# A change to a kernel

A Trainium2 kernel in raw Bass. Each change is traced through the code before it is run; then its result is given, and at the end why.

## The inputs

From the reference program:

~~~python
kernel_name = 'mk_cond_seq_d2_seqx_r4_2fb039'
~~~

The reference program's inputs, by name, type and shape:

~~~text
x: float32 [32, 256, 256]
cond_1024: float32 [32, 256]
L0_cond_norm1_w: float32 [256]
L0_cond_film1_w: float32 [256, 512]
L0_cond_film1_b: float32 [512]
L0_cond_q_w: float32 [256, 256]
L0_cond_q_b: float32 [256]
L0_cond_k_w: float32 [256, 256]
L0_cond_k_b: float32 [256]
L0_cond_v_w: float32 [256, 256]
L0_cond_v_b: float32 [256]
L0_cond_proj_w: float32 [256, 256]
L0_cond_proj_b: float32 [256]
L0_cond_norm2_w: float32 [256]
L0_cond_film2_w: float32 [256, 512]
L0_cond_film2_b: float32 [512]
L0_cond_mlp_w1: float32 [256, 1024]
L0_cond_mlp_b1: float32 [1024]
L0_cond_mlp_w2: float32 [1024, 256]
L0_cond_mlp_b2: float32 [256]
L1_cond_w_ada: float32 [256, 1536]
L1_cond_b_ada: float32 [1536]
L1_cond_w_qkv: float32 [256, 768]
L1_cond_w_proj: float32 [256, 256]
L1_cond_b_proj: float32 [256]
L1_cond_w_mlp1: float32 [256, 1024]
L1_cond_b_mlp1: float32 [1024]
L1_cond_w_mlp2: float32 [1024, 256]
L1_cond_b_mlp2: float32 [256]
~~~

## The kernel

This version passes the check below. Parts that the changes do not touch are left out, as marked.

~~~python
from contextlib import ExitStack
import concourse.bass as bass
from concourse import mybir
from concourse.alu_op_type import AluOpType as ALU
F32 = mybir.dt.float32
F32R = mybir.dt.float32r
ACT = mybir.ActivationFunctionType
AX = mybir.AxisListType.X
P = 128
EPS = 1e-6
UNROLL = 2
PEEL = 10
# ... lines 13 to 51 left out
def build(nc, a, out, mod_dram):
    NB, S, D = a["x"].shape
# ... lines 54 to 58 left out
    root, semaphores, events = ExitStack(), ExitStack(), {}
    def allocator(stack, prefix):
# ... lines 61 to 64 left out
        def sem(name):
            return semaphores.enter_context(nc.semaphore(prefix + name))
        def event(name, per=1):
# ... lines 68 to 71 left out
            else:
                events[name] = Event(semaphores.enter_context(nc.semaphore("e_" + name)), per)
            return events[name]
        return sb, ps, sem, event
    with semaphores, root:
        sb, ps, sem, event = allocator(root, "")
# ... lines 78 to 90 left out
        class Weight:
            def __init__(self, sb, sem, name, view):
# ... lines 93 to 97 left out
                self.s_read = sem(name + "_read") if name != "w2" else None
            def place(self, sb):
                self.hi = sb("wt_" + self.name + "_hi", [P, self.t * self.N], F32R)
                self.lo = sb("wt_" + self.name + "_lo", [P, self.t * self.N], F32R)
# ... lines 102 to 106 left out
            def emit_hi(self, eng, part=0, parts=1):
# ... lines 108 to 110 left out
                eng.activation(self.hi[:, c], self.raw[:, c], ACT.Copy).then_inc(self.s_hi, 1)
            def emit_lo(self, eng, part=0, parts=1, readers=0):
# ... lines 113 to 117 left out
                eng.tensor_tensor(self.lo[:, c], self.raw[:, c], self.hi[:, c].bitcast(F32), ALU.subtract).then_inc(self.s_lo, 1)
            def part(self, k, c0, n):
                return self.hi[:, k * self.N + c0:k * self.N + c0 + n], self.lo[:, k * self.N + c0:k * self.N + c0 + n]
# ... lines 121 to 143 left out
        def run_tasks(eng, order, tasks, before=lambda name, b: None, once=(), first=0, taken=()):
# ... lines 145 to 153 left out
        class NormBuffers:
            def __init__(self, name):
# ... lines 156 to 161 left out
                self.xhat = sb(name + "xhat", [P, TH * D])
                self.hi = [sb(f"{name}h_hi{u}", [P, KT * S], F32R) for u in range(UNROLL)]
                self.lo = [sb(f"{name}h_lo{u}", [P, KT * S], F32R) for u in range(UNROLL)]
        attention_norm, mlp_norm = NormBuffers("a_"), NormBuffers("m_")
        class Norm:
            def __init__(self, buffers, event, rms, scale, bank, reader, centred=False):
                self.rms, self.scale, self.bank, self.reader = rms, scale, bank, reader
                self.stat, self.mv, self.var, self.msq, self.rstd, self.xhat, self.hi, self.lo = (
                    buffers.stat, buffers.mv, buffers.var, buffers.msq, buffers.rstd, buffers.xhat, buffers.hi, buffers.lo)
# ... lines 171 to 175 left out
                self.e_xhat = event(n + "xhat")
                self.e_xc = event(n + "xc") if centred else None
                self.e_T = event(n + "T")
                self.e_hi = event(n + "hhi")
                self.e_lo = event(n + "hlo")
            def stats(self, eng, b, x_in=None):
# ... lines 182 to 202 left out
            def root(self, eng, b):
# ... lines 204 to 206 left out
            def normalize(self, eng, b):
                self.e_rstd.wait(eng, b)
                self.e_T.wait(eng, b.back(1))
                if eng is nc.gpsimd:
                    for h in range(TH):
                        mean = self.mv[:, 2 * h:2 * h + 1].broadcast_to([P, D])
                        ins = eng.tensor_tensor(self.xhat[:, h * D:(h + 1) * D], x_at(b)[:, h], mean, ALU.subtract)
                    self.e_xc.by(ins)
                    self.e_xc.wait(eng, b)
                    for h in range(TH):
                        o = self.xhat[:, h * D:(h + 1) * D]
# ... lines 218 to 220 left out
                for h in range(TH):
                    r = self.rstd[:, h:h + 1]
                    o = self.xhat[:, h * D:(h + 1) * D]
# ... lines 224 to 231 left out
            def transpose(self, eng, b, bank=None):
                bank = self.bank if bank is None else bank
                self.e_xhat.wait(eng, b)
                for t in range(KT):
                    for h in range(TH):
                        ins = eng.transpose(bank[:, t * S + h * P:t * S + (h + 1) * P],
                                            self.xhat[:, h * D + t * P:h * D + (t + 1) * P], ident[:, :])
                self.e_T.by(ins)
            def evac_hi(self, eng, b, bank=None):
# ... lines 241 to 244 left out
                for t in range(KT):
                    ins = eng.activation(self.hi[b.par][:, t * S:(t + 1) * S], bank[:, t * S:(t + 1) * S],
                                         ACT.Copy, scale=per_seq(self.scale, t, b))
                self.e_hi.by(ins)
            def evac_lo(self, eng, b, bank=None):
                bank = self.bank if bank is None else bank
                self.e_hi.wait(eng, b)
                for t in range(KT):
                    c = slice(t * S, (t + 1) * S)
                    ins = eng.scalar_tensor_tensor(out=self.lo[b.par][:, c], in0=bank[:, c],
                                                   scalar=per_seq(self.scale, t, b),
                                                   in1=self.hi[b.par][:, c].bitcast(F32),
                                                   op0=ALU.mult, op1=ALU.subtract)
                self.e_lo.by(ins)
            def tokens(self, b, t, h=None):
                c = slice(t * S, (t + 1) * S) if h is None else slice(t * S + h * P, t * S + (h + 1) * P)
                return self.hi[b.par][:, c], self.lo[b.par][:, c]
        def phase_l0_attention(mlp):
            with ExitStack() as st:
# ... lines 264 to 290 left out
                def add_bias(eng, bank, slot, dst, b, lo, norm_w):
                    for t in range(KT):
                        src, o = bank[:, (slot + t) * NB:(slot + t + 1) * NB], dst[:, t * NB:(t + 1) * NB]
                        if norm_w is None:
                            ins = eng.tensor_scalar(o, src, b[:, lo + t:lo + t + 1], None, ALU.add)
                        else:
                            ins = eng.tensor_scalar(o, src, b[:, lo + t:lo + t + 1], norm_w[:, t:t + 1], ALU.add, ALU.mult)
                    return ins
                with ExitStack() as pre:
# ... lines 300 to 309 left out
                    s_cond, s_f1, s_b1, s_id, s_T, s_cT, s_e, s_fix = (
                        psem(n) for n in ("cond", "f1", "b1", "id", "T", "cT", "e", "fix"))
# ... lines 312 to 317 left out
                    with nc.Block() as blk:
# ... lines 319 to 347 left out
                        def _(eng):
# ... lines 349 to 354 left out
                            for g, lo in enumerate((2 * D, 5 * D)):
                                eng.dma_start(b_gate[:, g * D:(g + 1) * D],
                                              a["L1_cond_b_ada"][lo:lo + D].partition_broadcast(NB)).then_inc(s_late, 16)
# ... lines 358 to 448 left out
                def gate_products(eng):
                    eng.wait_ge(s_fix2, 4)
                    for g, lo in enumerate((2 * D, 5 * D)):
                        for t in range(KT):
                            m = eng.matmul(pmod[0:NB, g * D:(g + 1) * D], actT[:, t * NB:(t + 1) * NB],
                                           w_ada[:, t * 6 * D + lo:t * 6 * D + lo + D], start=t == 0, stop=t == KT - 1)
# ... lines 455 to 462 left out
                LATE_DVE = {"modulation": 56, "gate sums": 16 * 4 + 8, "mlp bias": 16 * 7 + 8} | {
                    f"w1 lo{n}": 16 * (6 + n) + 13.5 for n in range(4)}
                LATE_ACT = {f"w1 hi{n}": 16 * (5 + n) + 12 for n in range(4)} | {f"w2 hi{n}": 16 * (5 + n) + 15 for n in range(4)}
                LATE_POOL = {f"w2 lo{n}": 16 * (6 + n) + 7 for n in range(4)}
                LATE_SP = {"ada": 0, "late loads": 48}
                NEXT_PE = {"B T": 541}
                NEXT_ACT = {"B hi": 546}
                NEXT_DVE = {"B stats": 523, "B xhat": 536.5, "B lo": 547}
                NEXT_POOL = {"B root": 527}
                def late_modulation(eng):
                    eng.wait_ge(s_late, 16 * 5)
                    for b, lo in ((b_film2, 0), (b_ada, 2), (b_ada, 8)):
                        eng.tensor_scalar(b[:, lo:lo + 2], b[:, lo:lo + 2], 1.0, None, ALU.add).then_inc(s_fix2, 1)
                    eng.wait_ge(s_fix2, 3)
                    eng.wait_ge(s_mod, 2)
                    for slot, (dst, b, lo, norm_w) in enumerate((
# ... lines 479 to 481 left out
                        ins = add_bias(eng, pmod, 2 * slot, dst, b, lo, norm_w)
# ... lines 483 to 500 left out
                T_PE = {"T": 22, "S": 39, "AV": 58, "q": 30, "v": 33, "pT": 52.5}
                T_ACT = {"xhat": 9.5, "hi_h": 23.5, "hi_q": 33.5, "hi_v": 37, "exp": 45, "hi_p": 54.5}
                T_DVE = {"stats": 0.5, "lo_h": 25.5, "lo_q": 35.5, "lo_v": 38, "max": 43.5, "lo_p": 55, "res": 62}
                T_POOL = {"root": 3, "xb": 50}
                T_SP = {"row": 30}
                EARLY = 0
                def tensor(eng):
# ... lines 508 to 553 left out
                    run_tasks(eng, schedule(EARLY, T_PE, LATE_PE, NEXT_PE), {
                        "B T": lambda b: heads["B"].norm.transpose(eng, b),
                        "film2": lambda b: film2_products(eng), "ada0": lambda b: ada_products(eng, (0, 1, 2, 3), 4),
                        "ada1": lambda b: ada_products(eng, (6, 7, 8, 9), 8), "gates": lambda b: gate_products(eng),
                        "T": transpose_x, "q": q_proj, "v": v_proj, "S": scores,
                        "mlp shift": lambda b: mlp_shift(eng),
                        "pT": transpose_p, "AV": attend}, once=LATE_PE | NEXT_PE)
                def scalar(eng):
# ... lines 562 to 580 left out
                    late = {f"w{w + 1} hi{n}": lambda b, w=w, n=n: mlp.w[w].emit_hi(eng, n, 4) for w in range(2) for n in range(4)}
                    run_tasks(eng, schedule(EARLY, T_ACT, LATE_ACT, NEXT_ACT), late | {
                        "B hi": lambda b: heads["B"].norm.evac_hi(eng, b),
                        "xhat": lambda b: norm.normalize(eng, b), "hi_h": lambda b: norm.evac_hi(eng, b),
                        "hi_q": hi_q,
                        "hi_v": lambda b: hi_plain(b, "v", bV, v_hi[b.par], e_v, UNROLL), "exp": exp,
                        "hi_p": lambda b: hi_plain(b, "p", bPT, pT_hi, e_pT, 1)}, once=LATE_ACT | NEXT_ACT)
                def vector(eng):
# ... lines 589 to 595 left out
                    def lo_plain(b, name, bk, hi, lo):
                        e_hi[name].wait(eng, b)
                        e_lo[name].by(eng.tensor_tensor(lo[:, :], bk[:, :], hi[:, :].bitcast(F32), ALU.subtract))
# ... lines 599 to 615 left out
                    late = {f"w1 lo{n}": lambda b, n=n: mlp.w[0].emit_lo(eng, n, 4, 1) for n in range(4)}
                    run_tasks(eng, schedule(EARLY, T_DVE, LATE_DVE, NEXT_DVE), late | {
                        "B stats": lambda b: heads["B"].norm.stats(eng, b),
                        "B xhat": lambda b: heads["B"].norm.normalize(eng, b),
                        "B lo": lambda b: heads["B"].norm.evac_lo(eng, b),
                        "modulation": lambda b: late_modulation(eng), "gate sums": lambda b: gate_sums(eng),
                        "mlp bias": lambda b: mlp.add_biases(eng, pmod, 0),
                        "stats": lambda b: norm.stats(eng, b, x_in), "lo_h": lambda b: norm.evac_lo(eng, b),
                        "lo_q": low_q,
                        "lo_v": lambda b: lo_plain(b, "v", bV, v_hi[b.par], v_lo[b.par]), "max": maximum,
                        "lo_p": lambda b: lo_plain(b, "p", bPT, pT_hi, pT_lo), "res": residual},
                              once=LATE_DVE | NEXT_DVE)
                def gpsimd(eng):
# ... lines 629 to 635 left out
                    late = {f"w2 lo{n}": lambda b, n=n: mlp.w[1].emit_lo(eng, n, 4) for n in range(4)}
                    run_tasks(eng, schedule(EARLY, T_POOL, LATE_POOL, NEXT_POOL), late | {
                        "B root": lambda b: heads["B"].norm.root(eng, b), "root": lambda b: norm.root(eng, b), "xb": add_bias},
                              once=LATE_POOL | NEXT_POOL)
# ... lines 640 to 691 left out
        def phase_mlp(mlp, prep, prev):
            l1 = mlp.layer == 1
            with ExitStack() as st:
# ... lines 695 to 700 left out
                w1, w2 = mlp.w
                bias1 = mlp.bias1
                if l1:
                    w2.place(sb)
                    w2.place_raw(sb)
# ... lines 706 to 730 left out
                def down(eng, b, u):
                    if not b.exists(NB):
                        return
                    if l1 and b.reg is None and b.off == 0:
                        eng.wait_ge(w2.s_lo, u + 1)
# ... lines 736 to 740 left out
                    for h in range(TH):
                        for d in range(2):
                            c = slice(d * S + h * P, d * S + (h + 1) * P)
                            ins = mm3(eng, obank[b.par][:, h * D:(h + 1) * D],
                                      [((g_hi[u][:, c], g_lo[u][:, c]), w2.part(2 * u + d, 0, D))],
# ... lines 746 to 822 left out
                def vector(eng):
                    def it(i):
# ... lines 825 to 828 left out
                        if f.exists(NB):
                            norm.stats(eng, f)
# ... lines 831 to 864 left out
                def gpsimd(eng):
                    def it(i):
                        last = i.off if not l1 and i.reg is None else None
                        if i.exists(NB):
                            norm.root(eng, i)
# ... lines 870 to 898 left out
                phase.norm, phase.e_res, phase.head_bank, phase.w2 = norm, e_res, head_bank, w2
# ... lines 900 to 902 left out
        class L1Prep:
# ... lines 904 to 969 left out
            def scalar(self, eng, i):
                if i == 3:
                    for n in "qk":
                        w = self.w[n]
                        eng.wait_ge(w.s_in, 1)
                        eng.activation(w.hi[:, :], w.raw[:, :], ACT.Copy).then_inc(w.s_hi, 1)
# ... lines 976 to 992 left out
                if i == 4:
                    eng.wait_ge(self.w["v"].s_read, 1)
                    eng.tensor_copy(self.cv[:, :], self.psum[:, self.COL["v"]:self.COL["v"] + KT * NB]).then_inc(self.s_cv, 1)
                    for n in "qk":
                        eng.wait_ge(self.w[n].s_read, 1)
                        ins = eng.tensor_copy(self.bias[n][:, :], self.psum[:, self.COL[n]:self.COL[n] + KT * NB])
                    ins.then_inc(self.s_cv, 1)
                    for n in "qk":
                        self.w[n].emit_lo(eng, readers=1)
                if i == 5:
                    eng.wait_ge(self.s_b, 16)
                    eng.wait_ge(self.w["proj"].s_read, 1)
                    eng.tensor_tensor(self.brow[:, :], self.psum[0:NB, self.PROJ_COL:self.PROJ_COL + D], self.brow[:, :], ALU.add)\
                       .then_inc(self.s_g, 1)
                    eng.wait_ge(self.s_g, 1)
                    eng.tensor_tensor(self.brow[:, :], gates[:, 0:D], self.brow[:, :], ALU.mult).then_inc(self.s_g, 1)
                    self.w["v"].emit_lo(eng, readers=1)
                    self.w["proj"].emit_lo(eng, readers=1)
                if i == 6:
                    self.mlp.add_biases(eng, self.psum, self.MLP_COL)
                    m = self.mlp
                    eng.wait_ge(m.s_b, 32)
                    eng.tensor_tensor(m.b2row[:, :], gates[:, D:2 * D], m.b2row[:, :], ALU.mult).then_inc(m.s_g, 1)
            def gpsimd(self, eng, i):
                if i >= 6 and i < 10:
                    self.mlp.w[0].emit_lo(eng, i - 6, 4, 1)
        def phase_l1_attention(prep, prev):
            with ExitStack() as st:
                sb, ps, sem, event = allocator(st, "C_")
                spair, stpair = bank_pairs[:2]
                ybank, misc = banks[4], banks[5:8]
                NT = NH // 2
                HALF = P // 2
                SLOT_ROWS, ROW_MAX, MAX_STEP = 4, 3, 32
                assert NH * CH == D and SLOT_ROWS * CH == HALF
                Q_SLOTS, K_SLOTS = ("hi", "hi", "lo"), ("lo", "hi", "hi")
                Q_DMAS, K_DMAS = 1 + len(Q_SLOTS), len(K_SLOTS)
                kx, qs = [None, None], [None, None]
                for u in range(UNROLL):
                    kx[u], qs[u] = sb(f"kx{u}", [P, NT * S], F32R), sb(f"qs{u}", [P, NT * S], F32R)
                    if u == 0:
                        qk = {n: sb(n, [P, KT * S], F32R) for n in ("q_hi", "q_lo", "k_hi", "k_lo")}
                NP = 4
                probs = [sb(f"probs{i}", [P, 2 * TH * S]) for i in range(NP)]
                s_m, s_kx, s_pad = sem("m"), sem("kx"), sem("pad")
                w_qk = {n: (prep.w[n].hi, prep.w[n].lo) for n in "qk"}
                vaug = [sb(f"vaug{u}", [P, TH * NH * 32]) for u in range(UNROLL)]
                negmax = [sb(f"negmax{w}", [P, TH * 8]) for w in range(2)]
                msplit = [sb(f"msplit{w}", [P, TH * 16]) for w in range(2)]
                mrow = [sb(f"mrow{w}", [16, S], F32R) for w in range(2)]
                ysb = [sb(f"ysb{w}", [P, 2 * S]) for w in range(2)]
                yrec = sb("yrec", [P, NH])
                ytok = sb("ytok", [P, TH * D])
                y_f, y_hi, y_lo = sb("y_f", [P, KT * S]), sb("y_hi", [P, KT * S], F32R), sb("y_lo", [P, KT * S], F32R)
                gbc = [sb(f"gbc{u}", [P, 2 * D]) for u in range(UNROLL)]
                tmp = sb("tmp", [P, TH * D])
                e_q, e_k, e_v, e_y2, e_pr = (event(n) for n in ("q", "k", "v", "y2", "pr"))
                e_hiq, e_hik, e_loq, e_lok, e_vev = (event(n) for n in ("hi_q", "hi_k", "lo_q", "lo_k", "hi_v"))
                s_qd, s_kd, s_md = ([[sem(f"{n}{w}{u}") for u in range(UNROLL)] for w in range(2)] for n in ("qd", "kd", "md"))
                e_s, e_st = event("s", NH), event("st", NH)
                e_max, e_exp = event("max", NT), event("exp", NT)
                e_mhi, e_mlo, e_mT, e_mrow = (event(n, 2) for n in ("mhi", "mlo", "mT", "mrow"))
                e_av = event("av", 4)
                e_ysb, e_y1, e_yrec, e_ytok = (event(n, 2) for n in ("ysb", "y1", "yrec", "ytok"))
                e_yf, e_yhi, e_ylo = event("yf"), event("yhi"), event("ylo")
                e_xb, e_tmp, e_res = event("xb"), event("tmp"), event("res")
                s_gin = [sem(f"gin{u}") for u in range(UNROLL)]
                scl = 1.0 / CH
                PAIRS = range(NT)
                T_PE = {"T": 0.39, "q": 5.79, "k": 9.20, "S0": 19.86, "S1": 23.32, "S2": 24.33, "S3": 25.58, "S4": 28.26,
                        "v": 29.29, "M0": 29.61, "S5": 29.92, "S6": 32.40, "S7": 34.64, "ST0": 35.40, "ST1": 36.05,
                        "M1": 38.49, "ST2": 39.37, "AV0": 40.05, "ST3": 41.12, "ST4": 41.60, "AV1": 42.52, "ST5": 44.60,
                        "ST6": 46.46, "Y1a": 46.57, "ST7": 48.41, "AV2": 48.80, "AV3": 51.54, "Y1b": 53.19, "Y2": 57.19,
                        "PR": 63.70}
                T_ACT = {"hi_h": 0.00, "hi_q": 6.62, "hi_k": 9.42, "mc0": 27.12, "vout": 27.97, "exp0": 32.35,
                         "exp1": 32.97, "mc1": 34.51, "exp2": 34.98, "exp3": 39.01, "exp4": 41.38, "Y0": 41.93,
                         "exp5": 42.32, "exp6": 44.20, "exp7": 45.99, "Y1": 48.47, "hi_y": 56.55}
                T_DVE = {"stats": 1.05, "lo_h": 13.37, "lo_q": 18.31, "lo_k": 22.52, "max0": 30.35, "max1": 32.44,
                         "max2": 33.51, "max3": 34.55, "ms0": 34.96, "max4": 37.07, "max5": 38.54, "max6": 39.74,
                         "max7": 42.63, "ms1": 45.97, "nY1a": 55.02, "nY1b": 63.94, "out": 71.75}
# ... lines 1073 to 1085 stand in the diff
                pe_order = schedule(0, T_PE)
                ring = [(k, n) for k, n in pe_order if n in BANK]
                def mbank(name):
                    return misc[BANK[name]]
                done = {"q": e_q, "k": e_k}
                done_hi, done_lo = {"q": e_hiq, "k": e_hik}, {"q": e_loq, "k": e_lok}
                head_bank = misc[1]
                norm = Norm(attention_norm, event, False, scale1a, mbank("T"), (e_v, 1), centred=True)
                freed = {"M0": (e_mrow, 1), "M1": (e_mrow, 2), "v": (e_vev, 1), "Y1a": (e_ytok, 1), "Y1b": (e_ytok, 2),
                         "T": (norm.e_lo, 1), "Y2": (e_yf, 1), "q": (e_loq, 1), "k": (e_lok, 1), "PR": (e_tmp, 1)}
                def bank_free(eng, name, b):
                    mine = [(k, n) for k, n in ring if BANK[n] == BANK[name]]
                    at = [n for _, n in mine].index(name)
                    i = Seq(b.reg, b.off + mine[at][0])
                    while not i.before_first():
                        at -= 1
                        if at < 0:
                            at, i = len(mine) - 1, i.back(1)
                        k, prev = mine[at]
                        if i.back(k).exists(NB):
                            ev, count = freed[prev]
                            ev.wait(eng, i.back(k), count)
                            return
                def qk_cm(eng, b, name, bank=None):
                    bank = mbank(name) if bank is None else bank
                    norm.e_lo.wait(eng, b)
                    w_hi, w_lo = w_qk[name]
                    for t in range(KT):
                        c = [slice(k * D + t * P, k * D + (t + 1) * P) for k in range(KT)]
                        ins = mm3(eng, bank[:, t * S:(t + 1) * S],
                                  [((w_hi[:, c[k]], w_lo[:, c[k]]), norm.tokens(b, k)) for k in range(KT)])
                    done[name].by(ins)
                def hi_bias(eng, b, name, bank=None):
                    bank = mbank(name) if bank is None else bank
                    landed, dmas = (s_qd, Q_DMAS) if name == "q" else (s_kd, K_DMAS)
                    prev_b = b.back(1)
                    if not prev_b.before_first():
                        for w in range(2):
                            eng.wait_ge(landed[w][prev_b.par], (prev_b.pair + 1) * dmas * 16)
                    done[name].wait(eng, b)
                    for t in range(KT):
                        c = slice(t * S, (t + 1) * S)
                        ins = eng.activation(qk[name + "_hi"][:, c], bank[:, c], ACT.Identity, bias=per_seq(prep.bias[name], t, b))
                    done_hi[name].by(ins)
                def lo_bias(eng, b, name, bank=None):
                    bank = mbank(name) if bank is None else bank
                    done_hi[name].wait(eng, b)
                    for t in range(KT):
                        c = slice(t * S, (t + 1) * S)
                        ins = eng.scalar_tensor_tensor(out=qk[name + "_lo"][:, c], in0=bank[:, c],
                                                       scalar=per_seq(prep.bias[name], t, b),
                                                       in1=qk[name + "_hi"][:, c].bitcast(F32), op0=ALU.add, op1=ALU.subtract)
                    done_lo[name].by(ins)
                def init_stacks(eng, u):
                    eng.activation(qs[u][:, :], zero_col[:, 0:1].broadcast_to([P, NT * S]), ACT.Copy)
                    eng.activation(kx[u][:, :], one_rows[:, 0:1].broadcast_to([P, NT * S]), ACT.Copy).then_inc(s_kx, 1)
                def half(stacked, b, w, first):
                    step = SLOT_ROWS if first < ROW_MAX else MAX_STEP
                    return stacked[b.par][first::step, 4 * w * S:(4 * w + 4) * S].bitcast(F32)\
                        .rearrange("p (t n) -> p t n", t=4)
                def clear(eng, b, w):
                    if b.reg is None and b.off < UNROLL:
                        eng.wait_ge(s_kx, b.off + 1)
                    else:
                        e_st.wait(eng, b.back(UNROLL), 8 * w + 8)
                    eng.dma_start(half(qs, b, w, ROW_MAX), zrow.unsqueeze(1).broadcast_to([4, 4, S]))\
                       .then_inc(s_qd[w][b.par], 16)
                def place(eng, b, w, name):
                    stacked, slots, landed = (qs, Q_SLOTS, s_qd) if name == "q" else (kx, K_SLOTS, s_kd)
                    done_lo[name].wait(eng, b)
                    for slot, part in enumerate(slots):
                        eng.dma_start(half(stacked, b, w, slot), qk[f"{name}_{part}"][:, w * S:(w + 1) * S].bitcast(F32))\
                           .then_inc(landed[w][b.par], 16)
                def head_stats(eng):
                    prep.finished(eng)
                    eng.tensor_reduce(one_rows[:, :], ident[:, ROW_MAX::MAX_STEP], AX, ALU.add).then_inc(s_m, 1)
                    norm.stats(eng, FIRST)
                def head_xhat(eng):
                    eng.memset(zero_col[:, :], 0.0).then_inc(s_m, 1)
                    eng.wait_ge(s_m, 2)
                    eng.memset(zrow, 0.0).then_inc(s_m, 1)
                    eng.wait_ge(s_m, 3)
                    norm.root(eng, FIRST)
# ... lines 1169 to 1198 left out
                def tensor(eng):
# ... lines 1200 to 1277 left out
                    tasks = {"T": lambda b: norm.transpose(eng, b),
# ... lines 1279 to 1287 left out
                    def before(name, b):
                        if name in BANK:
                            bank_free(eng, name, b)
                        if b.reg is None and (name, b.off) == ("T", 1):
# ... lines 1292 to 1303 left out
                    tasks |= {"D T": d_T, "D T1": d_T1}
# ... lines 1305 to 1307 left out
                    run_tasks(eng, schedule(0, T_PE, NEXT_PE), tasks, before, once=NEXT_PE, first=1)
                def scalar(eng):
# ... lines 1310 to 1346 left out
                    def d_w2(b, n):
                        e_st.wait(eng, Seq(None, NB - 2), NH)
                        heads["D"].w2.emit_hi(eng, n, 4)
# ... lines 1350 to 1352 left out
                    tasks |= {"D hi": lambda b: heads["D"].norm.evac_hi(eng, FIRST, heads["D"].head_bank),
                              "D hi1": lambda b: heads["D"].norm.evac_hi(eng, SECOND, heads["D"].head_bank)}
                    for u in range(4):
                        tasks[f"D w2 hi{u}"] = lambda b, u=u: d_w2(b, u)
# ... lines 1357 to 1360 left out
                    run_tasks(eng, schedule(0, T_ACT, NEXT_ACT), tasks, once=NEXT_ACT, first=1)
                def vector(eng):
# ... lines 1363 to 1403 left out
                    tasks = {"stats": lambda b: norm.stats(eng, b), "lo_h": lambda b: norm.evac_lo(eng, b),
# ... lines 1405 to 1414 left out
                    def d_stats(b, seq):
                        e_res.wait(eng, SECOND)
                        heads["D"].norm.stats(eng, seq)
                    tasks |= {"D stats": lambda b: d_stats(b, FIRST), "D stats1": lambda b: d_stats(b, SECOND),
                              "D xhat": lambda b: heads["D"].norm.normalize(eng, FIRST),
                              "D xhat1": lambda b: heads["D"].norm.normalize(eng, SECOND),
                              "D lo": lambda b: heads["D"].norm.evac_lo(eng, FIRST, heads["D"].head_bank),
                              "D lo1": lambda b: heads["D"].norm.evac_lo(eng, SECOND, heads["D"].head_bank)}
                    for u in range(4):
                        tasks[f"D split{u}"] = lambda b, u=u: d_split(b, u)
                    run_tasks(eng, schedule(0, T_DVE, NEXT_DVE), tasks, once=NEXT_DVE, first=1, taken=TAKEN)
                def gpsimd(eng):
# ... lines 1427 to 1448 left out
                    def d_w2(b, n):
                        e_st.wait(eng, Seq(None, NB - 2), NH)
                        heads["D"].w2.emit_lo(eng, n, 4)
# ... lines 1452 to 1454 left out
                    late = {f"D w2 lo{n}": lambda b, n=n: d_w2(b, n) for n in range(4)}
                    run_tasks(eng, schedule(0, T_POOL, NEXT_POOL), late | {
                        "D root": lambda b: heads["D"].norm.root(eng, FIRST),
                        "D root1": lambda b: heads["D"].norm.root(eng, SECOND), "D xb": d_xb,
                        "root": lambda b: norm.root(eng, b), "xhat": lambda b: norm.normalize(eng, b),
                        "lo_y": lo_y, "xb": add_bias, "res": residual}, once=NEXT_POOL, first=1)
                def sync(eng):
# ... lines 1462 to 1469 left out
                    def d_w2(b):
# ... lines 1471 to 1473 left out
                        heads["D"].w2.load(eng)
# ... lines 1475 to 1478 left out
                    tasks = {"gates": load_gates, "D w2": d_w2, "D gates": lambda b: d_gates(b, FIRST),
# ... lines 1480 to 1498 left out
        with near:
            sb_near, sem_near = on_the_right(near, "B_")
            mlp0 = Mlp(0, sb_near, sem_near)
            mlp0.w.append(Weight(sb_near, sem_near, "w2", a["L0_cond_mlp_w2"]))
# ... lines 1503 to 1511 left out
        with held:
            mlp1.w.append(Weight(None, allocator(held, "D_")[2], "w2", a["L1_cond_w_mlp2"]))
# ... lines 1514 to 1552 left out
~~~

## The check

Each version is built for the chip and then run in the instruction-level simulator with its race detector on. The run must end, and the outputs must be finite and agree with the reference within bounds. A version can fail by a data race, a semaphore race, a deadlock, NaN or inf, wrong values, a read of memory that it has not written, or a refusal by the build. The simulator fills memory that was never written with NaN and refuses most reads of bytes that still belong to an earlier tile.

## Change 1, to the kernel above

~~~diff
--- before.py
+++ after.py
@@ -1073,13 +1073,13 @@
                 T_POOL = {"root": 3.15, "xhat": 4.34, "xb": 61.10, "lo_y": 63.29, "res": 71.57}
                 T_SP = {"z0": 16.62, "q0": 21.01, "k0": 26.15, "z1": 27.99, "q1": 31.05, "k1": 31.54, "md0": 41.86,
                         "md1": 47.33, "gates": 56.36}
-                NEXT_PE = {"D T": 531.4, "D up0": 538, "D up1": 540, "D T1": 543, "D up2": 547.6, "D up3": 548,
+                NEXT_PE = {"D T": 525.95, "D up0": 538, "D up1": 540, "D T1": 537, "D up2": 547.6, "D up3": 548,
                            "D down0": 549.5, "D down1": 550.5, "D down2": 555}
-                NEXT_ACT = {"D hi": 530.2, "D w2 hi0": 535.1, "D w2 hi1": 536.1, "D w2 hi2": 537.1, "D w2 hi3": 540,
-                            "D hi1": 542, "D gelu0": 542.1, "D gelu1": 542.2, "D gelu2": 544.6, "D gelu3": 546}
-                NEXT_DVE = {"D stats": 528.1, "D xhat": 530.5, "D lo": 538.7, "D stats1": 538.8, "D xhat1": 542.1, "D lo1": 551.3,
+                NEXT_ACT = {"D hi": 525.98, "D w2 hi0": 535.1, "D w2 hi1": 536.1, "D w2 hi2": 537.1, "D w2 hi3": 540,
+                            "D hi1": 538, "D gelu0": 542.1, "D gelu1": 542.2, "D gelu2": 544.6, "D gelu3": 546}
+                NEXT_DVE = {"D stats": 516, "D xhat": 521, "D lo": 533.1, "D stats1": 533.2, "D xhat1": 535.9, "D lo1": 542.2,
                             "D split0": 552, "D split1": 553, "D split2": 560.1, "D split3": 560.2}
-                NEXT_POOL = {"D root": 529, "D w2 lo0": 536, "D w2 lo1": 537, "D root1": 540, "D w2 lo2": 543.8,
+                NEXT_POOL = {"D root": 517, "D w2 lo0": 543.4, "D w2 lo1": 543.5, "D root1": 534, "D w2 lo2": 543.8,
                              "D w2 lo3": 543.9, "D xb": 560}
                 NEXT_SP = {"D w2": 532, "D gates": 553, "D gates1": 554}
                 BANK = {"T": 2, "q": 2, "k": 1, "v": 2, "M0": 0, "M1": 0, "Y1a": 0, "Y1b": 1, "Y2": 0, "PR": 1}
~~~

### Trace

1. Hunk by hunk. The only hunk changes order keys in four dictionaries.
 - `NEXT_PE`: `D T` 531.4→525.95, `D T1` 543→537.
 - `NEXT_ACT`: `D hi` 530.2→525.98, `D hi1` 542→538.
 - `NEXT_DVE`: all six norm tasks move earlier. `D lo1` goes 551.3→542.2.
 - `NEXT_POOL`: `D root` 529→517, `D root1` 540→534, `D w2 lo0/lo1` 536/537→543.4/543.5.
 - Buffers touched are the D norm's (`stat`, `mv`, `var`, `rstd`, `xhat`, `hi`, `lo`), the D head bank and w2's halves. No shape, semaphore or allocation changes.

2. What places sequence 15 against these keys? `schedule` is left out. A base of 480 (16 sequences, period 32) fits the printed keys: `D split0` 552 follows `out` 480+71.75=551.75, and the new `D w2 lo0` 543.4 follows `lo_y` 543.29. The `misc[0]` chain also fits period 32: M0 29.61, M1 38.49, Y1a 46.57, Y2 57.19, next M0 61.61. The base is an inference.

3. First D norm: does any wait point backward? DVE has max3 514.55, ms0 514.96, `D stats` 516, max4 517.07. `d_stats` has `e_res.wait(eng, SECOND)`, a residual finished long before. Pool has `D root` 517 after `lo_y` of sequence 14 (511.29) and before its `res` (519.57). That `lo_y` depends on `Y2` of sequence 14 (PE 505.19), whose `nY1b` is at DVE 511.94, ahead of `D stats`. No cycle there.

4. `D xhat` (DVE 521) executes `self.e_rstd.wait(eng, b)`, fed by Pool's `D root`, already shown free. On PE, `D T` 525.95 sits between ST5 524.60 and ST6 526.46 and waits `e_xhat`. M1 (PE 518.49) depends on ms1 (DVE 525.97), which follows `D xhat` but needs nothing from `D T`. This also closes.

5. `D hi` (ACT 525.98) comes after exp6 524.20 and before exp7 525.99. exp6 needs ST6 at PE 526.46, just after `D T`, and PE does not wait on `D hi` there. `D lo` (DVE 533.1) waits `self.e_hi.wait(eng, b)`. nY1a (535.02) comes after it, while Y1a (PE 526.57) needs Y0 (ACT 521.93). No circle for the first sequence.

6. Second D norm: `D stats1` 533.2, Pool `D root1` 534 (after sequence 14's `res`, before `xb` 541.1), `D xhat1` 535.9, PE `D T1` 537 just before Y2 537.19. `normalize` has `self.e_T.wait(eng, b.back(1))`, satisfied by `D T`. Bank reuse between the two transposes is decided in left-out `d_T1`.

7. The last pair: `D hi1` at ACT 538, `D lo1` at DVE 542.2. Which sequence-15 tasks lie between? ACT issues `hi_y` at 536.55, before `D hi1`. DVE issues `nY1b` at 543.94, after `D lo1`. Before the change `D lo1` was at 551.3, after `nY1b`.

8. Does `hi_y` need `nY1b`? By the names and printed events, Y2 transposes `ytok`, which `nY1a` and `nY1b` fill (`e_ytok = event(..., 2)`, with `"Y1b": (e_ytok, 2)`). `hi_y` evacuates Y2's bank (`"Y2": (e_yf, 1)`). The bodies are left out. If the wait is for the full `ytok`, the circle is:
 - DVE stops at `D lo1` on `e_hi` of SECOND.
 - `D hi1` sits behind `hi_y` on ACT.
 - `hi_y` waits on Y2 at PE.
 - Y2 waits on `nY1b`, behind `D lo1` on DVE.
The Trainium skill's PSUM page states that ScalarE and VectorE queues are strict FIFO, so neither can step past its waiting instruction.

9. Could something remove that `nY1b`? The vector call passes `taken=TAKEN`, whose definition is not printed. If it takes sequence 15's `nY1b` off this order, the circle opens. No printed line shows this.

10. Remaining moves: Pool `D w2 lo0` at 543.4 now follows `lo_y`. Its `d_w2` waits `e_st` of NB-2 and w2's hi half from ACT 535.1. That ACT task precedes `hi_y`, so it adds no circle. `D up0` at PE 538 follows Y2, so the stalled Y2 blocks it as well.

11. Weighing: the moves of the first norm trace cleanly. The fault met is the order of `D lo1` against `nY1b` while `hi_y` stays ahead of `D hi1`, which predicts a cycle through DVE, ACT and PE. It would arise on every run, since queue order is fixed. Uncertainty rests in `TAKEN`, the base of 480 and the unseen task bodies. The forecast is a deadlock.

Verdict before the run: it deadlocks (chance of passing: 39 in 100).

### Result

The version deadlocked.

~~~text
DeadlockException: Deadlock detected!
simulate(): machine quiescent with 15 timeline(s) still parked — deadlock:
  Core 0: PE waits for DVE, DVE waits for ACT, ACT waits for PE.
  The program has branches, so an instruction said to be still to come may never run.
  Core 0: PE is stuck at I-5314 (Matmult, kernel.py:1262): e_ytok (Sem244) is 61 and must be >= 62. DVE I-11089 (TensorTensor, kernel.py:1393) would add 1, but comes 5 instructions after I-11082, where DVE is stuck; 2 more instructions would add to it.
  Core 0: DVE is stuck at I-11082 (TensorScalarPtr, kernel.py:254): e_m_hhi (Sem207) is 33 and must be >= 34. ACT I-8473 (Activation, kernel.py:246) would add 1, but comes 10 instructions after I-8459, where ACT is stuck; 10 more instructions would add to it.
  Core 0: ACT is stuck at I-8459 (EventSemaphore, just before kernel.py:1330): e_y2 (Sem216) is 30 and must be >= 31. PE I-5317 (Ma
~~~

## Trying a fix

Step 8 found this circle: PE's e_ytok 61 of 62 is Y2, DVE's e_m_hhi 33 of 34 is `D lo1`, and ACT's e_y2 30 of 31 is `hi_y`. The waiting sequence is 30, not 15. `D lo1` must follow `nY1b`, key 543.94; other moves stay.

~~~diff
--- before.py
+++ after.py
@@ -1078,5 +1078,5 @@
                 NEXT_ACT = {"D hi": 525.98, "D w2 hi0": 535.1, "D w2 hi1": 536.1, "D w2 hi2": 537.1, "D w2 hi3": 540,
                             "D hi1": 538, "D gelu0": 542.1, "D gelu1": 542.2, "D gelu2": 544.6, "D gelu3": 546}
-                NEXT_DVE = {"D stats": 516, "D xhat": 521, "D lo": 533.1, "D stats1": 533.2, "D xhat1": 535.9, "D lo1": 542.2,
+                NEXT_DVE = {"D stats": 516, "D xhat": 521, "D lo": 533.1, "D stats1": 533.2, "D xhat1": 535.9, "D lo1": 544,
                             "D split0": 552, "D split1": 553, "D split2": 560.1, "D split3": 560.2}
                 NEXT_POOL = {"D root": 517, "D w2 lo0": 543.4, "D w2 lo1": 543.5, "D root1": 534, "D w2 lo2": 543.8,
~~~

With key 544, DVE issues `nY1b` first, so Y2, `hi_y` and then `D hi1` can proceed before `D lo1` needs them. `D lo1` is still earlier than its original 551.3, and no count or allocation changes. The remaining risk is a second circle or a bank race from the earlier `D T1`, whose body and bank are left out. The queues had already passed most of the moved tasks, so a pass is more likely. Chance of passing: 85 in 100.

The patched version passed the check.

The pass confirms that `D lo1` at 544, behind `nY1b` at 543.94, opens the circle; the patched version was not run on a chip. It cures the fault with one key and adds no wait. The try's "must follow" is too strict: by the printed keys, `D hi1` ahead of `hi_y` on ACT would also break this circle, since `D T1` (537) stands before `Y2` (537.19) on PE. That order was not run, and the body of `d_T1` is left out. It gives up part of one move: `D lo1` comes 7.3 before its old key instead of 9.1. The other moves were run only together. The try matched `Y2` and `hi_y` to the message by names and counts, since their bodies are left out.

## Why change 1 failed

The deciding rule comes from the PSUM page: ScalarE and VectorE queues are strict FIFO. The TensorE page has matmuls start in program order. So a task that waits can be released only by work that does not stand behind it, directly or through another queue.

Before the change, `"D lo1": 551.3` placed the task after `nY1b` and protected this order. A chip would hang too (not run).

The trace in hindsight. Steps 7 and 8 decided it, with the right circle. Step 2 is false in "16 sequences, period 32": the counts 62 (two per sequence) and 31 both name sequence 30, and 34 on e_m_hhi fits 32 + 2, so there are 32 sequences with period 16. The base 480 was right, but it belongs to sequence 30, not "sequence 15"; the "sequence 14" of steps 3 and 6, at base 448, is sequence 28. Steps 3 to 6 therefore skipped the interleaved tasks of sequences 29 and 31. Step 8's condition on the full `ytok` rested on left-out bodies, and the 62 confirms it. Step 9's doubt over `TAKEN` closes, because the increment is still queued on DVE.

To carry over. When order keys of prefetched tasks move, place them among the overlapping sequences' tasks on every engine and check that no task waits, through another engine's FIFO queue, on work behind it on its own queue.
